# A change to a kernel

A Trainium2 kernel in raw Bass. Each change is traced through the code before it is run; then its result is given, and at the end why.

## The inputs

From the reference program:

~~~python
kernel_name = 'mk_macaron_d4_jaxref_r8_4f9ed2'
~~~

The reference program's inputs, by name, type and shape:

~~~text
L0_attn_x: float32 [4, 256, 256]
L0_attn_w_qkv: float32 [256, 768]
L0_attn_w_out: float32 [256, 256]
L0_attn_ln_scale: float32 [16]
L0_attn_ln_bias: float32 [16]
L0_ffn_lut: float32 [16]
L0_ffn_gate_idx: int32 [688, 256]
L0_ffn_up_idx: int32 [688, 256]
L0_ffn_down_idx: int32 [256, 688]
L1_attn_freqs: float32 [256, 32, 2]
L1_attn_wq_w: float32 [2048, 256]
L1_attn_wq_b: float32 [2048]
L1_attn_wkv_a_w: float32 [64, 256]
L1_attn_wkv_b_w: float32 [4096, 64]
L1_attn_norm_w: float32 [64]
L1_attn_out_w: float32 [256, 2048]
L1_attn_out_b: float32 [256]
L1_ffn_W_router: float32 [256, 8]
L1_ffn_We_gate: float32 [8, 256, 176]
L1_ffn_We_up: float32 [8, 256, 176]
L1_ffn_We_down: float32 [8, 176, 256]
L1_ffn_Ws_gate: float32 [256, 352]
L1_ffn_Ws_up: float32 [256, 352]
L1_ffn_Ws_down: float32 [352, 256]
L2_attn_Wq: float32 [256, 2048]
L2_attn_Wk: float32 [256, 2048]
L2_attn_Wv: float32 [256, 2048]
L2_attn_Wa: float32 [256, 16]
L2_attn_ba: float32 [16]
L2_attn_Wb: float32 [256, 16]
L2_attn_bb: float32 [16]
L2_attn_Wg: float32 [256, 2048]
L2_attn_Wo: float32 [2048, 256]
L2_attn_qcw: float32 [2048, 4]
L2_attn_qcb: float32 [2048]
L2_attn_kcw: float32 [2048, 4]
L2_attn_kcb: float32 [2048]
L2_attn_vcw: float32 [2048, 4]
L2_attn_vcb: float32 [2048]
L2_attn_ln_w: float32 [128]
L2_attn_ln_b: float32 [128]
L2_ffn_gate_w: float32 [64, 256]
L2_ffn_gate_up_proj: float32 [64, 256, 192]
L2_ffn_down_proj: float32 [64, 96, 256]
L2_ffn_shared_gate_w: float32 [192, 256]
L2_ffn_shared_up_w: float32 [192, 256]
L2_ffn_shared_down_w: float32 [256, 192]
L3_attn_wq: float32 [256, 256]
L3_attn_wk: float32 [256, 64]
L3_attn_wv: float32 [256, 64]
L3_attn_wo: float32 [256, 256]
L3_attn_wiq: float32 [256, 16]
L3_attn_wik: float32 [256, 16]
L3_attn_cwa: float32 [16]
L3_attn_cwb: float32 [16]
L3_ffn_w_up_q: int32 [1024, 256]
L3_ffn_w_up_scale: float32 [1024, 4]
L3_ffn_b_up: float32 [1024]
L3_ffn_w_up_lora_a: float32 [256, 16]
L3_ffn_w_up_lora_b: float32 [16, 1024]
L3_ffn_w_down_q: int32 [256, 1024]
L3_ffn_w_down_scale: float32 [256, 16]
L3_ffn_b_down: float32 [256]
L3_ffn_w_down_lora_a: float32 [1024, 16]
L3_ffn_w_down_lora_b: float32 [16, 256]
~~~

## The kernel

This version passes the check below. Parts that the changes do not touch are left out, as marked.

~~~python
import math
from contextlib import ExitStack
import concourse.bass as bass
from concourse import mybir
ALU = mybir.AluOpType
ACT = mybir.ActivationFunctionType
F32 = mybir.dt.float32
I32 = mybir.dt.int32
BF16 = mybir.dt.bfloat16
AX_X = mybir.AxisListType.X
AX_XY = mybir.AxisListType.XY
P = 128
BATCH, SEQ, D = 4, 256, 256
TOKENS = BATCH * SEQ
TILES = TOKENS // P
KC = D // P
HALF = 512
HALVES = TOKENS // HALF
# ... lines 19 to 24 left out
class Stage:
    def __init__(self, nc, name):
        self.nc, self.name, self.ctx, self.sems = nc, name, ExitStack(), []
        self.seen = nc.next_id()
    def __enter__(self):
        return self
    def sb(self, name, shape, dt=F32):
        return self.ctx.enter_context(self.nc.sbuf_tensor(f"{self.name}_{name}_{self.seen}", shape, dt))
    def ps(self, name, shape, dt=F32):
        return self.ctx.enter_context(self.nc.psum_tensor(f"{self.name}_{name}_{self.seen}", shape, dt))
    def sem(self, name):
        s = self.nc.alloc_semaphore(f"{self.name}_{name}_{self.seen}")
        self.sems.append(s)
        return s
# ... lines 39 to 49 left out
        def sb(name, shape, dt=F32):
            return ctx.enter_context(nc.sbuf_tensor(name, shape, dt))
        self.x = sb("x", [P, TILES, D])
        self.xnT = sb("xnT", [P, KC, TOKENS])
        self.ident = sb("ident", [P, P])
        self.ident_bf16 = sb("ident_bf16", [P, P], BF16)
        self.ones = sb("ones", [P, P])
        self.before = sb("before", [P, P])
        self.upto = sb("upto", [P, P])
        self.after = sb("after", [P, P])
# ... lines 60 to 80 left out
def start_stage(nc, core, x_in):
    with Stage(nc, "start") as st:
# ... lines 83 to 91 left out
        def _(pool):
            pool.memset(core.ident[:], 0.0).then_inc(filled, 1)
# ... lines 94 to 111 left out
def norm_stage(nc, core, kept=None, prefetch=None, x_loaded=None):
    with Stage(nc, "norm") as st:
# ... lines 114 to 132 left out
        def _(dve):
            for t in range(TILES):
                if x_loaded is not None and t % 2 == 0:
# ... lines 136 to 146 left out
            for h in range(HALVES):
# ... lines 148 to 150 left out
        def _(act):
            act.wait_ge(mean_var_done, TILES)
            act.activation(sd[:], mean_var[:, :, 1], ACT.Sqrt, bias=core.norm_eps[:]).then_inc(sd_done, 1)
            for h in range(HALVES):
                act.wait_ge(turned, KC * per_half * (h + 1))
                act.copy(core.xnT[:, 0, h * HALF:(h + 1) * HALF], turn[:, 0, h, :])
        @block.tensor
        def _(pe):
            for i in range(WARM):
                pe.matmul(turn[:, i % KC, (i // KC) % HALVES, :], core.ident[:], core.zeros[:, 0:HALF],
                          start=True, stop=True)
            for t in range(TILES):
                pe.wait_ge(xn_ready, t + 1)
                for c in range(KC):
                    pe.transpose(turn[:, c, t // per_half, (t % per_half) * P:(t % per_half + 1) * P],
                                 xn[:, t, c * P:(c + 1) * P], core.ident[:]).then_inc(turned, 1)
# ... lines 167 to 173 stand in the diff
        gate = [st.sb(f"gate{h}", [F0, HALF]) for h in range(HALVES)]
        hidden = [st.sb(f"hidden{b}", [F0, TOKENS]) for b in range(2)]
        sums = st.sb("sums", [P, KC, TOKENS])
        ps_gate = [st.ps(f"ps_gate{h}", [P, HALF]) for h in range(HALVES)]
        ps_up = [st.ps(f"ps_up{h}", [P, HALF]) for h in range(HALVES)]
        ps_down = [[st.ps(f"ps_down{c}{h}", [P, HALF]) for h in range(HALVES)] for c in range(KC)]
        turn_banks = (ps_gate[0], ps_up[0], ps_gate[1], ps_up[1])
        up_done = st.sem("up_done")
        silu_done = st.sem("silu_done")
        hidden_ready = st.sem("hidden_ready")
        down_done = st.sem("down_done")
        sums_ready = [st.sem(f"sums_ready{c}") for c in range(KC)]
        turned = st.sem("turned")
        block = st.block()
        @block.tensor
        def _(pe):
            def up(u):
                for h in range(HALVES):
                    if u > 0:
                        pe.wait_ge(hidden_ready, 2 * (u - 1) + h + 1)
                    for g, bank in ((0, ps_gate[h]), (1, ps_up[h])):
                        for c in range(KC):
                            at = (2 * c + g) * F0
                            mm = pe.matmul(bank[0:F0, :], w[:, u, at:at + F0],
                                           core.xnT[:, c, h * HALF:(h + 1) * HALF],
                                           start=(c == 0), stop=(c == KC - 1))
                    mm.then_inc(up_done, 1)
# ... lines 201 to 209 stand in the diff
            up(0)
            for u in range(1, UNITS0):
                up(u)
                down(u - 1)
            down(UNITS0 - 1)
            pe.wait_ge(hidden_ready, 2 * UNITS0)
            for q, bank in enumerate(turn_banks):
                for c in range(KC):
                    pe.wait_ge(sums_ready[c], q // 2 + 1)
                for r in range(2):
                    t = 2 * q + r
                    for c in range(KC):
                        tr = pe.transpose(bank[:, (r * KC + c) * P:(r * KC + c + 1) * P],
                                          sums[:, c, t * P:(t + 1) * P], core.ident[:])
                tr.then_inc(turned, 1)
        @block.scalar
        def _(act):
            for u in range(UNITS0):
                for h in range(HALVES):
                    act.wait_ge(up_done, 2 * u + h + 1)
                    if u > 0:
                        act.wait_ge(hidden_ready, 2 * (u - 1) + h + 1)
                    act.activation(gate[h][:], ps_gate[h][0:F0, :], ACT.Silu).then_inc(silu_done, 1)
            for h in range(HALVES):
                act.wait_ge(down_done, UNITS0 + h)
                act.copy(sums[:, 0, h * HALF:(h + 1) * HALF], ps_down[0][h][:]).then_inc(sums_ready[0], 1)
        @block.vector
        def _(dve):
            def mix(u):
                for h in range(HALVES):
                    dve.wait_ge(silu_done, 2 * u + h + 1)
                    if u >= 2:
                        dve.wait_ge(down_done, u - 1)
                    dve.tensor_tensor(hidden[u % 2][:, h * HALF:(h + 1) * HALF], gate[h][:], ps_up[h][0:F0, :],
                                      ALU.mult).then_inc(hidden_ready, 1)
            for u in range(UNITS0):
                mix(u)
            for h in range(HALVES):
                dve.wait_ge(down_done, UNITS0 + h)
                dve.tensor_copy(sums[:, 1, h * HALF:(h + 1) * HALF], ps_down[1][h][:]).then_inc(sums_ready[1], 1)
            for q, bank in enumerate(turn_banks):
# ... lines 251 to 289 stand in the diff
        down_done = st.sem("down_done")
# ... lines 291 to 296 stand in the diff
            sp.wait_ge(zeroed, 1)
            for u in range(UNITS0):
                sp.dma_start(idx[:, u, 0:IN0], in_idx[u]).then_inc(idx_loaded[u], 16)
                sp.dma_start(idx[0:F0, u, IN0:N], out_idx[u]).then_inc(idx_loaded[u], 16)
            if idle is not None:
                idle(sp)
# ... lines 303 to 351 stand in the diff
                for r in range(2):
                    t = 2 * q + r
                    for c in range(KC):
                        tr = pe.transpose(bank[:, (r * KC + c) * P:(r * KC + c + 1) * P],
                                          sums[:, c, t * P:(t + 1) * P], core.ident[:])
# ... lines 357 to 436 stand in the diff
            for q, bank in enumerate(turn_banks):
                dve.wait_ge(turned, q + 1)
                part = core.x[:, 2 * q:2 * q + 2, :].rearrange("p t d -> p (t d)")
                dve.scalar_tensor_tensor(out=part, in0=bank[:], scalar=0.5, in1=part, op0=ALU.mult, op1=ALU.add)
HEAD = 16
HALF_HEAD = HEAD // 2
HEADS = D // HEAD
class AttentionWeights:
    def __init__(self, nc, ctx, name, columns):
        def sb(tensor, shape):
            return ctx.enter_context(nc.sbuf_tensor(f"{name}_{tensor}", shape, F32))
        self.w_qkv = sb("w_qkv", [P, KC, columns])
        self.angle = sb("angle", [P, 2, 2, HALF_HEAD])
        self.w_out = sb("w_out", [P, KC, D])
# ... lines 451 to 456 left out
def rope_qkv_stage(nc, core, name, held, heads, qk, v_cols, v_view):
    N = heads * HEAD
    with Stage(nc, name) as st:
        w, angle, loaded = held.w_qkv, held.angle, held.qkv_loaded
        raw = [st.sb(f"raw{b}", [P, N]) for b in range(2)]
        by_cos = [st.sb(f"by_cos{b}", [P, N]) for b in range(2)]
        by_sin = [st.sb(f"by_sin{b}", [P, N]) for b in range(2)]
# ... lines 464 to 489 left out
        def _(act):
            for t in range(TILES):
# ... lines 492 to 495 left out
                act.copy(raw[t % 2][:], ps_qk[t % 2][:, 0:N]).then_inc(raw_ready, 1)
# ... lines 497 to 530 left out
def turn_stage(nc, core, name, src, chunks, dst, affine=None):
    with Stage(nc, name) as st:
        columns = st.sb("columns", [P, 2])
        loaded = st.sem("loaded")
        banks = [st.ps(f"bank{b}", [P, 4, P]) for b in range(4)]
# ... lines 536 to 538 left out
        if affine is not None:
            @block.sync
            def _(sp):
                sp.dma_start(columns[:], affine).then_inc(loaded, 16)
# ... lines 543 to 551 left out
        def _(act):
            if affine is not None:
                act.wait_ge(loaded, 16)
            for t in range(0, TILES, 2):
                act.wait_ge(turned, t + 1)
                out, bank = dst[:, :, t * P:(t + 1) * P], banks[t % 4][:, 0:chunks, :]
                if affine is None:
                    act.copy(out, bank).then_inc(copied[0], 1)
# ... lines 560 to 574 left out
def project_stage(nc, core, name, oT, held):
    with Stage(nc, name) as st:
        w, loaded = held.w_out, held.out_loaded
        banks = [st.ps(f"bank{q}", [P, 2, D]) for q in range(4)]
# ... lines 579 to 594 left out
def l0_head_norm_stage(nc, core, qk):
    PER = 2
    STEPS = TILES // PER
    ROWS = PER * 2 * HEADS
    with Stage(nc, "head_norm") as st:
# ... lines 600 to 638 left out
        def _(act):
            for s in range(STEPS):
# ... lines 641 to 645 left out
                act.activation(sd[s][:], spread[s][:], ACT.Sqrt, bias=core.norm_eps[:],
                               scale=1.0 / HEAD).then_inc(sd_ready, 1)
def l0_attention(nc, core, held, head_rows, affine):
    WIDE = 32
    GROUP = P // HEAD
    ROWS = P // WIDE
    with ExitStack() as ctx:
        def sb(name, shape):
            return ctx.enter_context(nc.sbuf_tensor(f"l0a_{name}", shape, F32))
        v1 = sb("v1", [P, TILES, HEADS, WIDE])
        qkT = sb("qkT", [P, 2 * KC, TOKENS])
        with nc.sbuf_tensor("l0a_qk", [P, TILES, 2 * D], F32) as qk:
# ... lines 658 to 662 left out
        with Stage(nc, "l0_heads") as st:
            own = st.sb("own", [P, GROUP])
            own_k = [st.sb(f"own_k{i}", [P, ROWS, TOKENS]) for i in range(2)]
            NB = 3
# ... lines 667 to 686 left out
            PAIRS = BATCH * HEADS // 2
# ... lines 688 to 748 left out
            def _(act):
                def take(m):
# ... lines 751 to 753 left out
                    act.copy(raw[m % 2][:], ps_o[:, 0:SEQ]).then_inc(raw_ready, 1)
# ... lines 755 to 764 left out
            def _(dve):
                def normalise(m):
# ... lines 767 to 773 left out
                    at = ROWS * HEAD * group
# ... lines 775 to 807 left out
        def sb(tensor, shape):
            return ctx.enter_context(nc.sbuf_tensor(f"{name}_{tensor}", shape, F32))
# ... lines 810 to 827 left out
def l1_experts_stage(nc, core, name, t, xn, rows, results, held, idle):
    E = EXPERTS1
# ... lines 830 to 835 left out
    with Stage(nc, name) as st:
# ... lines 837 to 842 left out
        keep = st.sb("keep", [P, TILES, E], BF16)
        ones = st.sb("ones", [P, E])
        spare = st.sb("spare", [P, 1])
# ... lines 846 to 848 left out
        full = st.sb("full", [P, E, TILES])
# ... lines 850 to 871 left out
        gate = [st.sb(f"gate{b}", [P, EXPERT1]) for b in range(2)]
        hidden = [st.sb(f"hidden{b}", [P, EXPERT1]) for b in range(2)]
# ... lines 874 to 910 left out
        hidden_ready = st.sem("hidden_ready")
# ... lines 912 to 936 left out
        def _(pool):
            pool.memset(logit[:, :, E:], LARGEST).then_inc(padded, 1)
            pool.iota(twice[:], pattern=[[TOP1 * P, TILES]], base=0, channel_multiplier=TOP1).then_inc(const_step, 1)
            pool.memset(keep[:], 1.0).then_inc(const_step, 1)
# ... lines 941 to 944 left out
            pool.memset(keep[:, :, 0:1], 0.0).then_inc(const_ready, 1)
            pool.tensor_copy(starts_f32[:], starts[:]).then_inc(const_ready, 1)
            pool.tensor_copy(tile_no_f32[:], tile_no[:]).then_inc(const_ready, 1)
            for k, source in enumerate((xn, xn_second)):
                pool.tensor_scalar(source[:, :, D], twice[:], float(k) - NOWHERE, None, ALU.add).then_inc(rows_ready, 1)
# ... lines 950 to 966 left out
        def _(pe):
# ... lines 968 to 976 left out
            def shared_out_of(n):
# ... lines 978 to 980 left out
                for r in range(2):
                    at = slice((2 * n + r) * P, (2 * n + r + 1) * P)
# ... lines 983 to 1013 left out
            def down(i, expert):
                pe.wait_ge(h_ready, i + 1)
                if i >= 2:
                    pe.wait_ge(e_ready, i - 1)
                for j in range(2):
                    mm = pe.matmul(bank_e[i % 2][:, 0, :], hiddenT[i % 2][:, j, :],
                                   w_out[:, bass.ds(expert, 1), j, :].rearrange("p a d -> p (a d)"),
                                   start=(j == 0), stop=(j == 1))
                mm.then_inc(e_filled, 1)
# ... lines 1023 to 1085 left out
        def _(dve):
# ... lines 1087 to 1141 left out
            for s in range(SHARED):
                h, u = s // UNITS1, s % UNITS1
                at = slice(h * HALF, (h + 1) * HALF)
# ... lines 1145 to 1159 left out
            for n in range(TILES // 2):
                dve.wait_ge(shared_down, n + 1)
                part = core.x[:, 2 * n:2 * n + 2, :]
# ... lines 1163 to 1165 left out
            def take_x(i):
# ... lines 1167 to 1171 left out
                if i % CHUNK == 0:
                    chunk = chunks[i // CHUNK]
                    at = slice(chunk.start, chunk.stop)
# ... lines 1175 to 1199 left out
LATENT = 64
# ... lines 1201 to 1206 left out
        def sb(name, shape):
            return ctx.enter_context(nc.sbuf_tensor(f"l1w_{name}", shape, F32))
        self.wa = sb("wa", [P, KC, LATENT])
        self.gain = sb("gain", [P, LATENT])
        self.columns = sb("columns", [P, 3, HEADS1])
# ... lines 1212 to 1226 left out
def l1_latent_stage(nc, core, wt, lat, latT, q_fold, q_bias, o_fold):
    SCALE = 1.0 / float(DH1) ** 0.5
    with Stage(nc, "latent") as st:
# ... lines 1230 to 1237 left out
        ps = st.ps("ps", [P, TILES, LATENT])
        turn = st.ps("turn", [P, HALVES, HALF])
        ps_bias = st.ps("ps_bias", [P, PAIRS1, 2])
        fold = [st.ps(f"fold{i}", [P, HALF]) for i in range(4)]
# ... lines 1242 to 1274 left out
        def _(pe):
# ... lines 1276 to 1283 left out
            for g in range(4):
                for i in range(2):
                    p = 2 * g + i
                    for c in range(KC):
                        for e in range(2):
                            h = 2 * p + e
                            at = (i * KC + c) * P + e * LATENT
# ... lines 1291 to 1313 left out
        def _(act):
# ... lines 1315 to 1325 left out
            for e in range(2):
                rows = slice(e * LATENT, (e + 1) * LATENT)
# ... lines 1328 to 1332 left out
        def _(dve):
# ... lines 1334 to 1347 left out
            for e in range(2):
                rows = slice(e * LATENT, (e + 1) * LATENT)
# ... lines 1350 to 1352 left out
            for e in range(2):
                rows = slice(e * LATENT, (e + 1) * LATENT)
# ... lines 1355 to 1367 left out
def wide_project_stage(nc, core, name, oT, project, early, heads, l3):
    w_up, w_down, up_q, up_scale, up_a, up_b, down_q, down_scale, down_a, down_b = l3
    with Stage(nc, name) as st:
# ... lines 1371 to 1380 left out
        banks = [st.ps(f"bank{q}", [P, 2, D]) for q in range(4)]
        ranks = [st.ps(f"rank{i}", [P, HALF]) for i in range(4)]
        projected = st.sem("projected")
        taken = st.sem("taken")
# ... lines 1385 to 1387 left out
        up_done = st.sem("up_done")
# ... lines 1389 to 1469 left out
        banks = [st.ps(f"bank{q}", [P, 2, D]) for q in range(4)]
# ... lines 1471 to 1497 left out
        def sb(name, shape):
            return ctx.enter_context(nc.sbuf_tensor(f"l1a_{name}", shape, F32))
# ... lines 1500 to 1508 left out
            mask = st.sb("mask", [P, 2 * P])
            logit = [st.sb(f"logit{i}", [P, 3 * P]) for i in range(4)]
            shift = st.sb("shift", [P, 4, 2])
# ... lines 1512 to 1521 left out
            mask_ready = st.sem("mask_ready")
# ... lines 1523 to 1689 left out
TAPS = 4
CHUNKS2 = SEQ // P
LOG_BEFORE, LOG_UPTO, B, NEG_B, NEG_BG, TO_END, FROM_START = range(7)
COLUMNS = 7
# ... lines 1694 to 1701 left out
        upto = st.sb("upto", [P, HEADS2, TILES])
        sums = st.sb("sums", [P, 3, TILES, HEADS2])
        rows = st.sb("rows", [P, P])
        ps = st.ps("ps", [P, TILES, 2 * HEADS2])
        banks = [st.ps(f"bank{i}", [P, HALF]) for i in range(4)]
# ... lines 1707 to 1719 left out
        taken = st.sem("taken")
# ... lines 1721 to 1791 left out
        p, more = h + 1, h + 1 < HEADS2
# ... lines 1793 to 1819 left out
def l2_heads_stage(nc, core, w_heads, conv_heads, table, rows, ln_w, ln_b, oT, w, spare, project):
# ... lines 1821 to 1826 left out
    PAIR = 2 * P + BK
    SY = BATCH
    S = range(SY)
# ... lines 1830 to 1845 left out
        gate = [spare[1][:, b * CHUNKS3 // 2:(b + 1) * CHUNKS3 // 2, :].rearrange("p c d -> p (c d)") for b in range(2)]
# ... lines 1847 to 1863 left out
        on = st.sb("on", [P, TILES, DH2])
# ... lines 1865 to 1869 left out
        bank = [[st.ps(f"bank{c}{i}", [P, SY, P]) for i in range(3)] for c in range(2)]
# ... lines 1871 to 1894 left out
        def columns(h, k, c):
            return table[:, h, k, :].rearrange("p (s c) -> p c s", c=CHUNKS2)[:, c, :]
# ... lines 1897 to 2157 left out
            def silu(p, which):
                act.wait_ge(conv_step, conv_count(p, which, TAPS - 2))
                if which == V:
                    if p >= 1:
                        act.wait_ge(filled["b12"], nth["b12", "v", p - 1])
                elif p >= 2:
                    act.wait_ge(filled["b12"], nth["b12", "qs", p - 2])
                act.activation(feat[which][p % 2][:], taps[which][:].rearrange("p s n -> p (s n)"), ACT.Silu)\
                    .then_inc(feat_ready[which], 1)
# ... lines 2167 to 2497 left out
def l2_attention(nc, core, rows, w_gates, b_gates, w_heads, conv_heads, ln_w, ln_b, w_out, l3):
    with ExitStack() as ctx:
# ... lines 2500 to 2502 left out
        with nc.sbuf_tensor("l2a_table", [P, HEADS2, COLUMNS, TILES], F32) as table:
# ... lines 2504 to 2506 left out
def l2_experts_stage(nc, core, name, t, xn, results, cleared, held):
    E, S = EXPERTS2, CAPACITY2
    EG = HALF // S
    GROUPS = E // EG
    PAIRS = EG // 2
# ... lines 2512 to 2516 left out
    with Stage(nc, name) as st:
# ... lines 2518 to 2520 left out
        shift = st.sb("shift", [P, TILES])
# ... lines 2522 to 2524 left out
        keep = st.sb("keep", [P, TILES, E], BF16)
# ... lines 2526 to 2529 left out
        slot = st.sb("slot", [P, S], BF16)
# ... lines 2531 to 2546 left out
        gate = st.sb("gate", [P, PAIRS, F2])
        hidden = [st.sb(f"hidden{b}", [P, PAIRS, F2]) for b in range(2)]
# ... lines 2549 to 2563 left out
        ROWS = P // PAIRS
# ... lines 2565 to 2597 left out
        hidden_ready = st.sem("hidden_ready")
# ... lines 2599 to 2614 left out
        def _(sp):
# ... lines 2616 to 2630 left out
            rows = results.rearrange("(t p k) d -> t p k d", p=P, k=TOP2)
# ... lines 2632 to 2673 left out
        def _(pe):
# ... lines 2675 to 2683 left out
            def shared_out_of(n):
# ... lines 2685 to 2689 left out
                for r in range(2):
                    at = slice((2 * n + r) * P, (2 * n + r + 1) * P)
# ... lines 2692 to 2749 left out
            def down(g):
                pe.wait_ge(h_ready, g + 1)
                for i in range(2):
                    if g >= 1:
                        pe.wait_ge(eo_ready, 2 * (g - 1) + i + 1)
                    for q in range(2):
                        for j in range(2):
                            e = 4 * i + 2 * q + j
                            mm = pe.matmul(bank_e[i][BOTH[j], q, :], hiddenT[g % 2][:, e * S:(e + 1) * S],
                                           w_out[g % SETS][:, e, :], start=True, stop=True)
                    mm.then_inc(e_filled, 1)
# ... lines 2761 to 2811 left out
        def _(act):
# ... lines 2813 to 2817 left out
            for s in range(UNITS):
                h, u = s // SHARED2, s % SHARED2
                at = slice(h * HALF, (h + 1) * HALF)
                banks = shared_banks[s % 2]
# ... lines 2822 to 2832 left out
            for g in range(GROUPS):
# ... lines 2834 to 2847 left out
                for i in range(2):
                    act.wait_ge(e_filled, 2 * g + i + 1)
                    act.copy(eo[b][:, 2 * i:2 * i + 2, :], bank_e[i][:]).then_inc(eo_ready, 1)
# ... lines 2851 to 2856 left out
        def _(dve):
# ... lines 2858 to 2863 left out
            def one_hot(g, q):
# ... lines 2865 to 2868 left out
                for i in range(0, TILES, TILES // pieces):
                    some = slice(i, i + TILES // pieces)
                    dve.tensor_tensor(hot[g % 2][:, q, some],
                                      slot[:].unsqueeze(1).unsqueeze(1).broadcast_to([P, TILES // pieces, 2, S]),
                                      slot_of[:, some, e:e + 2].unsqueeze(3).broadcast_to([P, TILES // pieces, 2, S]),
                                      ALU.is_equal).then_inc(hot_ready, 1)
# ... lines 2875 to 2916 left out
            dve.tensor_scalar(shift[:], best[:, :, PADS], -1.0, None, ALU.mult).then_inc(shift_ready, 1)
# ... lines 2918 to 2920 left out
            dve.tensor_scalar(chosen[:], marked[:, :, 0:E], -LARGEST, None, ALU.is_equal).then_inc(chosen_ready, 1)
# ... lines 2922 to 2940 left out
            def add_shared(n):
                dve.wait_ge(shared_down, n + 1)
                part = core.x[:, 2 * n:2 * n + 2, :]
# ... lines 2944 to 2950 left out
            for g in range(GROUPS):
                for i in range(2):
# ... lines 2953 to 2955 left out
                    dve.tensor_tensor(hidden[g % 2][:, 2 * i:2 * i + 2, :], gate[:, 2 * i:2 * i + 2, :],
                                      up_of[i][:, :, F2:], ALU.mult).then_inc(hidden_ready, 1)
# ... lines 2958 to 2975 left out
            for s in range(UNITS):
                h, u = s // SHARED2, s % SHARED2
                at = slice(h * HALF, (h + 1) * HALF)
# ... lines 2979 to 3000 left out
def l1_ffn(nc, core, name, t, n, idle=None):
# ... lines 3002 to 3004 left out
        norm_stage(nc, core, xn, prefetch=held.load)
# ... lines 3006 to 3010 left out
        norm_stage(nc, core, xn, prefetch=held.load)
# ... lines 3012 to 3021 left out
def l3_ffn_stage(nc, core, name, w_up, w_down, b_up, b_down, idle=None, out=None):
    with Stage(nc, name) as st:
        bias = st.sb("bias", [P, CHUNKS3])
        row = st.sb("row", [P, D])
        hidden = st.sb("hidden", [P, CHUNKS3, TOKENS])
        NB = 4
        ps_up = [st.ps(f"ps_up{i}", [P, HALF]) for i in range(NB)]
        ps_down = [st.ps(f"ps_down{i}", [P, 2, D]) for i in range(4)]
        loaded = st.sem("loaded")
        up_done = st.sem("up_done")
# ... lines 3032 to 3036 left out
        added = st.sem("added")
# ... lines 3038 to 3040 left out
        def _(sp):
            sp.dma_start(bias[:], b_up).then_inc(loaded, 16)
# ... lines 3043 to 3045 left out
            if out is not None:
                for q in range(4):
                    sp.wait_ge(added, q + 1)
# ... lines 3049 to 3052 left out
        def _(pe):
            for f in range(CHUNKS3):
                for h in range(HALVES):
# ... lines 3056 to 3061 left out
                    mm.then_inc(up_done, 1)
# ... lines 3063 to 3069 left out
        def _(act):
            act.wait_ge(loaded, 32)
            for f in range(CHUNKS3):
                act.wait_ge(up_done, HALVES * f + 1)
                act.activation(hidden[:, f, 0:HALF], ps_up[HALVES * f % NB][:], ACT.Relu,
                               bias=bias[:, f:f + 1]).then_inc(first_half, 1)
        @block.vector
        def _(dve):
# ... lines 3078 to 3082 left out
            for f in range(CHUNKS3):
                dve.wait_ge(up_done, HALVES * f + 2)
# ... lines 3085 to 3087 left out
            for q in range(4):
                dve.wait_ge(down_done, 2 * q + 2)
                part = core.x[:, 2 * q:2 * q + 2, :]
                dve.scalar_tensor_tensor(out=part, in0=ps_down[q][:], scalar=0.5, in1=part,
                                         op0=ALU.mult, op1=ALU.add).then_inc(added, 1)
def l3_attention(nc, core, held, head_rows, window, pool_w):
    SCALE = 1.0 / float(HEAD) ** 0.5
    GROUP = P // HEAD
    with ExitStack() as ctx:
        def sb(name, shape):
            return ctx.enter_context(nc.sbuf_tensor(f"l3a_{name}", shape, F32))
# ... lines 3099 to 3104 left out
        with Stage(nc, "l3_heads") as st:
            taste = st.sb("taste", [P, 2, HEAD])
            rows = st.sb("rows", [P, GROUP])
            inside = st.sb("inside", [P, 2, P])
            diagonal = st.sb("diagonal", [P, P])
            term = [st.sb(f"term{b}", [P, 2, KV3, HEAD]) for b in range(2)]
# ... lines 3111 to 3116 left out
            both = st.sb("both", [P, TILES, 2, KV3])
# ... lines 3118 to 3129 left out
            ps_w = st.ps("ps_w", [P, HALF])
# ... lines 3131 to 3135 left out
            term_ready = st.sem("term_ready")
# ... lines 3137 to 3143 left out
            w_ready = st.sem("w_ready")
# ... lines 3145 to 3175 left out
            def _(sp):
                sp.dma_start(taste[:], pool_w.partition_broadcast(P)).then_inc(loaded, 16)
                sp.dma_start(rows[:], head_rows).then_inc(loaded, 16)
# ... lines 3179 to 3236 left out
            def _(act):
# ... lines 3238 to 3243 left out
                for t in range(TILES):
# ... lines 3245 to 3247 left out
                    act.activation(e[t % 2][:], z[t % 2][:], ACT.Exp, scale=SCALE).then_inc(e_ready, 1)
# ... lines 3249 to 3262 left out
            def _(pool):
# ... lines 3264 to 3266 left out
                for t in range(TILES):
                    pool.wait_ge(w_ready, 1)
# ... lines 3269 to 3271 left out
            def _(dve):
# ... lines 3273 to 3278 left out
                for t in range(TILES):
                    if t >= 2:
                        dve.wait_ge(logit_ready, t - 1)
                    dve.tensor_tensor(term[t % 2][:], keys(t).unsqueeze(1).broadcast_to([P, 2, KV3, HEAD]),
                                      taste[:].unsqueeze(2).broadcast_to([P, 2, KV3, HEAD]), ALU.mult)\
                        .then_inc(term_ready, 1)
                    dve.wait_ge(term_ready, t + 1)
# ... lines 3286 to 3300 left out
                dve.tensor_scalar(w[:], w[:], 0.5, None, ALU.mult).then_inc(w_ready, 1)
                dve.wait_ge(w_ready, 1)
# ... lines 3303 to 3312 left out
                def shift(t):
# ... lines 3314 to 3338 left out
def build(nc, t, out):
    with ExitStack() as ctx:
        core = Core(nc, ctx)
        start_stage(nc, core, t["x"])
        with nc.sbuf_tensor("l0_w", [P, UNITS0, IN0 + D], F32) as w:
# ... lines 3344 to 3362 left out
        w_up = ctx.enter_context(nc.sbuf_tensor("l3_w_up", [P, KC, HIDDEN3], F32))
        w_down = ctx.enter_context(nc.sbuf_tensor("l3_w_down", [P, CHUNKS3, D], F32))
# ... lines 3365 to 3370 left out
        norm_stage(nc, core)
        l3_ffn_stage(nc, core, "l3_ffn_a", w_up, w_down, t["l3_bias_up"], t["l3_bias_down"],
                     idle=lambda sp: held.load(sp, t["l3_qkv"], t["angles"], t["l3_wo"]))
        norm_stage(nc, core)
        l3_attention(nc, core, held, t["head_rows"], t["l3_window"], t["l3_pool"])
        norm_stage(nc, core)
        l3_ffn_stage(nc, core, "l3_ffn_b", w_up, w_down, t["l3_bias_up"], t["l3_bias_down"], out=out)
def kernel(**inputs):
    import numpy as np
    import concourse.bacc as bacc
    from concourse.bass_utils import run_bass_kernel_spmd
    def arr(name):
        return np.asarray(inputs[name])
    def in_units(gate, up, units, f):
        g = gate.reshape(KC, P, units, f)
# ... lines 3386 to 3392 stand in the diff
        "l0_in_idx": in_units(filled_up(arr("L0_ffn_gate_idx")).T, filled_up(arr("L0_ffn_up_idx")).T, UNITS0, F0)
        .reshape(UNITS0, P, IN0),
        "l0_out_idx": filled_up(arr("L0_ffn_down_idx").T).reshape(UNITS0, F0, D),
    }
    inv = (1.0 / np.float32(10000.0) ** (np.arange(0, HEAD, 2, dtype=np.float32) / HEAD)).astype(np.float32)
    theta = np.arange(SEQ, dtype=np.float32)[:, None] * inv[None, :]
    a["angles"] = np.stack([np.cos(theta), np.sin(theta)], 1).astype(np.float32).reshape(2, P, 2, HALF_HEAD)\
        .transpose(1, 0, 2, 3)
    a["head_rows"] = np.kron(np.eye(P // HEAD), np.ones((HEAD, 1))).astype(np.float32)
    a["l0_qkv"] = arr("L0_attn_w_qkv")
    a["l0_affine"] = np.tile(np.stack([arr("L0_attn_ln_scale"), arr("L0_attn_ln_bias")], axis=1), (P // HEAD, 1))
    a["l0_wo"] = arr("L0_attn_w_out")
    a["l1_in_w"] = np.concatenate([arr("L1_ffn_We_gate"), arr("L1_ffn_We_up")], axis=2)\
        .reshape(EXPERTS1, KC, P, HIDDEN1).transpose(2, 0, 1, 3)
    a["l1_out_w"] = arr("L1_ffn_We_down").reshape(EXPERTS1, 2, PART1, D).transpose(2, 0, 1, 3)
    def filled_out(w, axis):
        return np.concatenate([w, np.zeros([UNITS1 * F1 - SHARED1 if i == axis else n
                                            for i, n in enumerate(w.shape)], w.dtype)], axis=axis)
    a["l1_shared_in_w"] = in_units(*(filled_out(arr(f"L1_ffn_Ws_{k}"), 1) for k in ("gate", "up")), UNITS1, F1).transpose(1, 0, 2, 3, 4)
# ... lines 3412 to 3416 left out
    turns = np.repeat(arr("L1_attn_freqs")[:HEADS1], 2, axis=1)
    still = np.tile(np.array([1.0, 0.0], np.float32), (HEADS1, DH1 - ROPE1, 1))
    a["l1_columns"] = np.concatenate([arr("L1_attn_wq_b").reshape(HEADS1, DH1, 1),
                                      np.concatenate([still, turns], axis=1)], axis=2).transpose(1, 2, 0)
# ... lines 3421 to 3475 left out
~~~

## The check

Each version is built for the chip and then run in the instruction-level simulator with its race detector on. The run must end, and the outputs must be finite and agree with the reference within bounds. A version can fail by a data race, a semaphore race, a deadlock, NaN or inf, wrong values, a read of memory that it has not written, or a refusal by the build. The simulator fills memory that was never written with NaN and refuses most reads of bytes that still belong to an earlier tile. The race detector takes semaphore waits and drains, with what follows from them, as order. Queue order serves between TensorE's matmuls and transposes, except in the row-tile case below; on another engine it does not order a compute instruction's write after an earlier compute instruction's read, whatever the distance. It also counts as data races, when nothing orders them, two engines on one PSUM bank and 32-partition quadrant, reads included; two matmuls from different row tiles of one tiling mode into one bank and quadrant; and two Pool instructions in which different Q7 cores both read or both write the same 16 partitions, the cores being counted from each operand's start partition. A wait on an engine's compute instruction covers its earlier compute instructions. Most reads of SBUF or PSUM bytes last written under another tensor's name are refused, padding included.

## Change 1, to the kernel above

~~~diff
--- before.py
+++ after.py
@@ -167,7 +167,7 @@
 LUT = 16
 INTER0 = 688
 F0, UNITS0 = 115, 6
-NO_ENTRY = LUT
+PADDING = 0
 IN0 = KC * 2 * F0
 def l0_ffn_stage(nc, core, name, w):
     with Stage(nc, name) as st:
@@ -201,9 +201,10 @@
             def down(u):
                 for h in range(HALVES):
                     pe.wait_ge(hidden_ready, 2 * u + h + 1)
+                    rows = min(F0, INTER0 - u * F0)
                     for c in range(KC):
-                        mm = pe.matmul(ps_down[c][h][:], w[0:F0, u, IN0 + c * P:IN0 + (c + 1) * P],
-                                       hidden[u % 2][:, h * HALF:(h + 1) * HALF],
+                        mm = pe.matmul(ps_down[c][h][:], w[0:rows, u, IN0 + c * P:IN0 + (c + 1) * P],
+                                       hidden[u % 2][0:rows, h * HALF:(h + 1) * HALF],
                                        start=(u == 0), stop=(u == UNITS0 - 1))
                     if h == 1 or u == UNITS0 - 1:
                         mm.then_inc(down_done, 1)
@@ -251,39 +252,59 @@
                 dve.wait_ge(turned, q + 1)
                 part = core.x[:, 2 * q:2 * q + 2, :].rearrange("p t d -> p (t d)")
                 dve.scalar_tensor_tensor(out=part, in0=bank[:], scalar=0.5, in1=part, op0=ALU.mult, op1=ALU.add)
+LEAVES = LUT // 2
+def folded_bits(entry):
+    first = abs(entry - (LUT - 1) / 2)
+    second = abs(first - LUT / 4)
+    third = abs(second - LUT / 8)
+    return entry >= LUT // 2, first < LUT / 4, second < LUT / 8, third < LUT / 16
+def l0_joins():
+    live = list(range(LEAVES))
+    joins = []
+    for bit in (2, 1, 0):
+        kept = []
+        for a, b in zip(live[0::2], live[1::2]):
+            into, taken = (b, a) if folded_bits(2 * a)[bit] else (a, b)
+            joins.append((bit, into, taken))
+            kept.append(into)
+        live = kept
+    return joins, live[0]
 def l0_decode_ffn_stage(nc, core, name, w, lut, in_idx, out_idx, idle=None):
     N = IN0 + D
-    FIRST = ((0, 1), (2,), (3, 4), (5,), (6, 7), (8,), (9, 10), (11,), (12, 13), (14, 15))
-    OTHERS = ((0, 1), (2, 3, 4), (5, 6), (7, 8, 9), (10, 11), (12, 13), (14, 15))
-    SLOTS = 5
-    def operands(u):
-        return OTHERS if u else FIRST
-    def upto(u):
-        return len(FIRST) + (u - 1) * len(OTHERS) if u else 0
-    def parts_of(u):
-        return (range(0, 3), range(3, 5), range(5, 7)) if u else (range(0, 4), range(4, 7), range(7, 10))
+    PART = N // 2
+    STEPS = 2 * UNITS0
+    JOINS, ROOT = l0_joins()
+    PER_BIT = [sum(bit == n for bit, _, _ in JOINS) for n in range(3)]
+    TALL, HIGH, OUTER = range(3)
+    def rows_of(u):
+        return min(F0, INTER0 - u * F0)
     with Stage(nc, name) as st:
         gate = st.sb("gate", [F0, HALF])
         hidden = [st.sb(f"hidden{b}", [F0, TOKENS]) for b in range(2)]
         sums = st.sb("sums", [P, KC, TOKENS])
         table = st.sb("table", [P, LUT])
+        flips = st.sb("flips", [P, LEAVES], I32)
+        shift = st.sb("shift", [P, 6])
         idx = st.sb("idx", [P, UNITS0, N], I32)
-        term = [st.sb(f"term{b}", [P, N]) for b in range(SLOTS)]
-        second = [st.sb(f"second{b}", [P, N]) for b in range(2)]
+        fold = [st.sb(f"fold{i}", [P, PART]) for i in range(3)]
+        odd = [st.sb(f"odd{b}", [P, PART], I32) for b in range(2)]
+        leaf = [st.sb(f"leaf{k}", [P, PART]) for k in range(LEAVES - 1)]
         ps_gate = st.ps("ps_gate", [P, HALF])
         ps_up = st.ps("ps_up", [P, HALF])
-        ps_w = [st.ps(f"ps_w{i}", [P, HALF]) for i in range(2)]
+        ps_mask = [st.ps(f"ps_mask{i}", [P, HALF]) for i in range(2)]
         ps_down = [[st.ps(f"ps_down{c}{h}", [P, HALF]) for h in range(HALVES)] for c in range(KC)]
-        turn_banks = (ps_gate, ps_up, *ps_w)
-        columns = (slice(0, HALF), slice(HALF, N))
+        turn_banks = (ps_gate, ps_up, *ps_mask)
+        mask_of = {OUTER: ps_mask[0], HIGH: ps_mask[1], TALL: ps_mask[0]}
         zeroed = st.sem("zeroed")
+        shifts_ready = st.sem("shifts_ready")
         table_loaded = st.sem("table_loaded")
+        flips_ready = st.sem("flips_ready")
         idx_loaded = [st.sem(f"idx_loaded{u}") for u in range(UNITS0)]
-        looked_up = st.sem("looked_up")
-        term_ready = st.sem("term_ready")
-        term_summed = st.sem("term_summed")
-        added = st.sem("added")
-        w_ready = st.sem("w_ready")
+        folded = st.sem("folded")
+        odd_ready = st.sem("odd_ready")
+        mask_ready = [st.sem(f"mask_ready{bit}") for bit in range(3)]
+        leaf_ready = st.sem("leaf_ready")
+        joined = st.sem("joined")
         up_done = st.sem("up_done")
         silu_done = st.sem("silu_done")
         hidden_ready = st.sem("hidden_ready")
@@ -291,6 +312,17 @@
         sums_ready = [st.sem(f"sums_ready{c}") for c in range(KC)]
         turned = st.sem("turned")
         block = st.block()
+        middle, quarter, eighth, above_tall, above_high, above_outer = (shift[:, i:i + 1] for i in range(6))
+        def columns(v):
+            return slice(v % 2 * PART, (v % 2 + 1) * PART)
+        def leaf_of(v, k):
+            return w[:, v // 2, columns(v)] if k == ROOT else leaf[k - (k > ROOT)][:]
+        def mask(bit):
+            return mask_of[bit][:, 0:PART]
+        def joined_by(v, bit=0):
+            return len(JOINS) * v + sum(PER_BIT[bit:])
+        def banks(u, h):
+            return ps_mask if (u, h) == (UNITS0 - 1, 1) else (ps_gate, ps_up)
         @block.sync
         def _(sp):
             sp.dma_start(table[:], lut.partition_broadcast(P)).then_inc(table_loaded, 16)
@@ -303,49 +335,37 @@
         @block.gpsimd
         def _(pool):
             pool.memset(idx[64:P, :, IN0:N], 0).then_inc(zeroed, 1)
+            pool.wait_ge(zeroed, 1)
+            for column, value in ((middle, -(LUT - 1) / 2), (quarter, -LUT / 4), (eighth, -LUT / 8),
+                                  (above_tall, 1 - LUT / 2), (above_high, LUT / 4 + 0.5), (above_outer, LUT / 8 + 0.5)):
+                pool.memset(column, value).then_inc(shifts_ready, 1)
         @block.tensor
         def _(pe):
-            def decode(u, part):
-                for m in parts_of(u)[part]:
-                    n = upto(u) + m
-                    if m == 0 and u >= 1:
-                        pe.wait_ge(w_ready, 2 * u)
-                    pe.wait_ge(term_ready, n + 1)
-                    for bank, at in zip(ps_w, columns):
-                        mm = pe.matmul(bank[:, 0:at.stop - at.start], core.ident[:], term[n % SLOTS][:, at],
-                                       start=(m == 0), stop=(m == len(operands(u)) - 1))
-                    mm.then_inc(term_summed, 1)
             def up(u, h):
-                pe.wait_ge(w_ready, 2 * (u + 1))
-                if 2 * u + h >= 1:
+                pe.wait_ge(joined, joined_by(2 * u + 1))
+                if 2 * u + h >= 1 and banks(u, h) is not ps_mask:
                     pe.wait_ge(hidden_ready, 2 * u + h)
-                for g, bank in ((0, ps_gate), (1, ps_up)):
+                for g, bank in enumerate(banks(u, h)):
                     for c in range(KC):
                         at = (2 * c + g) * F0
                         mm = pe.matmul(bank[0:F0, :], w[:, u, at:at + F0], core.xnT[:, c, h * HALF:(h + 1) * HALF],
                                        start=(c == 0), stop=(c == KC - 1))
                 mm.then_inc(up_done, 1)
             def down(u, h):
+                rows = rows_of(u)
                 pe.wait_ge(hidden_ready, 2 * u + h + 1)
                 for c in range(KC):
-                    mm = pe.matmul(ps_down[c][h][:], w[0:F0, u, IN0 + c * P:IN0 + (c + 1) * P],
-                                   hidden[u % 2][:, h * HALF:(h + 1) * HALF],
+                    mm = pe.matmul(ps_down[c][h][:], w[0:rows, u, IN0 + c * P:IN0 + (c + 1) * P],
+                                   hidden[u % 2][0:rows, h * HALF:(h + 1) * HALF],
                                    start=(u == 0), stop=(u == UNITS0 - 1))
                 mm.then_inc(down_done, 1)
-            for part in range(3):
-                decode(0, part)
             for u in range(UNITS0):
-                more = u + 1 < UNITS0
                 up(u, 0)
-                if more:
-                    decode(u + 1, 0)
+                if u > 0:
+                    down(u - 1, 1)
                 up(u, 1)
-                if more:
-                    decode(u + 1, 1)
                 down(u, 0)
-                if more:
-                    decode(u + 1, 2)
-                down(u, 1)
+            down(UNITS0 - 1, 1)
             for q, bank in enumerate(turn_banks):
                 for c in range(KC):
                     pe.wait_ge(sums_ready[c], q // 2 + 1)
@@ -357,80 +377,118 @@
                 tr.then_inc(turned, 1)
         @block.scalar
         def _(act):
-            def keep(u):
-                act.wait_ge(term_summed, upto(u + 1))
-                for bank, at in zip(ps_w, columns):
-                    act.copy(w[:, u, at], bank[:, 0:at.stop - at.start]).then_inc(w_ready, 1)
-            keep(0)
+            def fold_index(v):
+                if v % 2 == 0:
+                    act.wait_ge(idx_loaded[v // 2], 32)
+                if v > 0:
+                    act.wait_ge(mask_ready[HIGH], v)
+                act.activation(fold[0][:], idx[:, v // 2, columns(v)], ACT.Abs, bias=middle).then_inc(folded, 1)
+                act.wait_ge(folded, 3 * v + 1)
+                if v > 0:
+                    act.wait_ge(mask_ready[OUTER], v)
+                act.activation(fold[1][:], fold[0][:], ACT.Abs, bias=quarter).then_inc(folded, 1)
+                act.wait_ge(folded, 3 * v + 2)
+                if v > 0:
+                    act.wait_ge(odd_ready, v)
+                act.activation(fold[2][:], fold[1][:], ACT.Abs, bias=eighth).then_inc(folded, 1)
+            def make_odd(v):
+                act.wait_ge(folded, 3 * v + 3)
+                if v >= 2:
+                    act.wait_ge(leaf_ready, LEAVES * (v - 1))
+                act.activation(odd[v % 2][:], fold[2][:], ACT.Copy, bias=-0.5 - LUT / 16).then_inc(odd_ready, 1)
+            def make_mask(v, bit):
+                if bit == OUTER:
+                    act.wait_ge(folded, 3 * v + 2)
+                    if v > 0:
+                        act.wait_ge(joined, joined_by(v - 1))
+                    act.activation(mask(bit), fold[1][:], ACT.Relu, bias=above_outer, scale=-1.0)\
+                        .then_inc(mask_ready[bit], 1)
+                elif bit == HIGH:
+                    act.wait_ge(folded, 3 * v + 1)
+                    if v > 0:
+                        act.wait_ge(joined, joined_by(v - 1, HIGH))
+                    act.activation(mask(bit), fold[0][:], ACT.Relu, bias=above_high, scale=-1.0)\
+                        .then_inc(mask_ready[bit], 1)
+                else:
+                    act.wait_ge(joined, joined_by(v, OUTER))
+                    act.activation(mask(bit), idx[:, v // 2, columns(v)], ACT.Relu, bias=above_tall)\
+                        .then_inc(mask_ready[bit], 1)
+            def silu(u, h):
+                act.wait_ge(up_done, 2 * u + h + 1)
+                if 2 * u + h >= 1:
+                    act.wait_ge(hidden_ready, 2 * u + h)
+                act.activation(gate[:], banks(u, h)[0][0:F0, :], ACT.Silu).then_inc(silu_done, 1)
+            act.wait_ge(shifts_ready, 6)
+            fold_index(0)
+            make_odd(0)
+            for v in range(2):
+                make_mask(v, OUTER)
+                make_mask(v, HIGH)
+                fold_index(v + 1)
+                make_odd(v + 1)
+                make_mask(v, TALL)
             for u in range(UNITS0):
                 for h in range(HALVES):
-                    act.wait_ge(up_done, 2 * u + h + 1)
-                    if 2 * u + h >= 1:
-                        act.wait_ge(hidden_ready, 2 * u + h)
-                    act.activation(gate[:], ps_gate[0:F0, :], ACT.Silu).then_inc(silu_done, 1)
-                if u + 1 < UNITS0:
-                    keep(u + 1)
+                    v = 2 * (u + 1) + h
+                    if v < STEPS:
+                        make_mask(v, OUTER)
+                        make_mask(v, HIGH)
+                    if v + 1 < STEPS:
+                        fold_index(v + 1)
+                        make_odd(v + 1)
+                    silu(u, h)
+                    if v < STEPS:
+                        make_mask(v, TALL)
             for h in range(HALVES):
                 act.wait_ge(down_done, 2 * (UNITS0 - 1) + h + 1)
                 act.copy(sums[:, 0, h * HALF:(h + 1) * HALF], ps_down[0][h][:]).then_inc(sums_ready[0], 1)
         @block.vector
         def _(dve):
-            lookups = [0]
-            inner = [0]
-            sums_made = []
-            def look_up(u, j, out):
-                lookups[0] += 1
-                dve.tensor_scalar(out, idx[:, u, :], float(j), table[:, j:j + 1], ALU.is_equal, ALU.mult)\
-                    .then_inc(looked_up, 1)
-            def make_terms(u, part):
-                if part == 0:
-                    dve.wait_ge(idx_loaded[u], 32)
-                for m in parts_of(u)[part]:
-                    n = upto(u) + m
-                    slot = term[n % SLOTS]
-                    if n >= SLOTS:
-                        dve.wait_ge(term_summed, n - SLOTS + 1)
-                    entries = operands(u)[m]
-                    if len(entries) == 1:
-                        j = entries[0]
-                        dve.tensor_scalar(slot[:], idx[:, u, :], float(j), table[:, j:j + 1], ALU.is_equal, ALU.mult)\
-                            .then_inc(term_ready, 1)
+            def make_leaves(v):
+                dve.wait_ge(odd_ready, v + 1)
+                if v > 0:
+                    dve.wait_ge(joined, joined_by(v - 1))
+                for k in range(LEAVES):
+                    set_entry = 2 * k if folded_bits(2 * k)[3] else 2 * k + 1
+                    other = 4 * k + 1 - set_entry
+                    dve.tensor_scalar(leaf_of(v, k).bitcast(I32), odd[v % 2][:], flips[:, k:k + 1],
+                                      table[:, other:other + 1].bitcast(I32), ALU.bitwise_and, ALU.bitwise_xor)\
+                        .then_inc(leaf_ready, 1)
+            def join(v, wanted):
+                for n, (bit, into, taken) in enumerate(JOINS):
+                    if bit != wanted:
                         continue
-                    look_up(u, entries[0], slot[:])
-                    for j in entries[1:]:
-                        spare = second[len(sums_made) % 2]
-                        if len(sums_made) >= 2:
-                            dve.wait_ge(*sums_made[-2])
-                        look_up(u, j, spare[:])
-                        dve.wait_ge(looked_up, lookups[0])
-                        if j != entries[1]:
-                            dve.wait_ge(*sums_made[-1])
-                        if j == entries[-1]:
-                            dve.tensor_tensor(slot[:], slot[:], spare[:], ALU.add).then_inc(term_ready, 1)
-                            sums_made.append((term_ready, n + 1))
-                        else:
-                            dve.tensor_tensor(slot[:], slot[:], spare[:], ALU.add).then_inc(added, 1)
-                            inner[0] += 1
-                            sums_made.append((added, inner[0]))
+                    dve.wait_ge(mask_ready[bit], v + 1)
+                    if bit == OUTER:
+                        dve.wait_ge(leaf_ready, LEAVES * v + max(into, taken) + 1)
+                    else:
+                        made = [m for m, (_, x, _) in enumerate(JOINS[:n]) if x in (into, taken)]
+                        dve.wait_ge(joined, len(JOINS) * v + max(made) + 1)
+                    dve.copy_predicated(leaf_of(v, into), mask(bit).bitcast(I32), leaf_of(v, taken)).then_inc(joined, 1)
             def mix(u, h):
                 dve.wait_ge(silu_done, 2 * u + h + 1)
                 if u >= 2:
                     dve.wait_ge(down_done, 2 * (u - 2) + h + 1)
-                dve.tensor_tensor(hidden[u % 2][:, h * HALF:(h + 1) * HALF], gate[:], ps_up[0:F0, :], ALU.mult)\
+                dve.tensor_tensor(hidden[u % 2][:, h * HALF:(h + 1) * HALF], gate[:], banks(u, h)[1][0:F0, :], ALU.mult)\
                     .then_inc(hidden_ready, 1)
             dve.wait_ge(table_loaded, 16)
-            for part in range(3):
-                make_terms(0, part)
+            entries = table[:].bitcast(I32).rearrange("p (k two) -> p k two", two=2)
+            dve.tensor_tensor(flips[:], entries[:, :, 0], entries[:, :, 1], ALU.bitwise_xor).then_inc(flips_ready, 1)
+            dve.wait_ge(flips_ready, 1)
+            for v in range(2):
+                make_leaves(v)
+                for bit in (OUTER, HIGH, TALL):
+                    join(v, bit)
             for u in range(UNITS0):
-                more = u + 1 < UNITS0
-                if more:
-                    make_terms(u + 1, 0)
-                mix(u, 0)
-                if more:
-                    make_terms(u + 1, 1)
-                mix(u, 1)
-                if more:
-                    make_terms(u + 1, 2)
+                for h in range(HALVES):
+                    v = 2 * (u + 1) + h
+                    if v < STEPS:
+                        make_leaves(v)
+                        join(v, OUTER)
+                    mix(u, h)
+                    if v < STEPS:
+                        join(v, HIGH)
+                        join(v, TALL)
             for h in range(HALVES):
                 dve.wait_ge(down_done, 2 * (UNITS0 - 1) + h + 1)
                 dve.tensor_copy(sums[:, 1, h * HALF:(h + 1) * HALF], ps_down[1][h][:]).then_inc(sums_ready[1], 1)
@@ -3386,7 +3444,7 @@
         u = up.reshape(KC, P, units, f)
         return np.stack([g, u], axis=3).transpose(2, 1, 0, 3, 4)
     def filled_up(idx):
-        return np.concatenate([idx, np.full((UNITS0 * F0 - INTER0, D), NO_ENTRY, idx.dtype)])
+        return np.concatenate([idx, np.full((UNITS0 * F0 - INTER0, D), PADDING, idx.dtype)])
     a = {
         "x": arr("L0_attn_x").reshape(TOKENS, D),
         "lut": arr("L0_ffn_lut"),
~~~

### Trace

1. Hunks in order.
- Constants: `NO_ENTRY` becomes `PADDING = 0`.
- `l0_ffn_stage.down`: contraction cut to `rows`; touches `w`, `hidden`, `ps_down`.
- Helpers `folded_bits`, `l0_joins`. New tiles `flips`, `shift`, `fold[3]`, `odd[2]`, `leaf[7]`. `ps_w` becomes `ps_mask`. New semaphores `shifts_ready`, `flips_ready`, `folded`, `odd_ready`, `mask_ready[3]`, `leaf_ready`, `joined`.
- `columns`, `leaf_of`, `mask`, `joined_by`, `banks`.
- Pool: six `shift` memsets. PE: `decode` and the `w_ready` waits go; `up` waits on `joined`; order changes.
- ACT: folds, odd, masks, silu. DVE: leaves, joins, mix.
- Host: padding index 0.

2. Sizes. IN0 = 460, N = 716, PART = 358, STEPS = 12. PSUM holds 2 + 2 + 4 = 8 banks; a mask is 1432 bytes of a 2 KiB bank. SBUF: 12 × 1432 = 17184 bytes replace 7 × 2864 = 20048, so use falls. `rows` is 115 for u < 5 and 688 − 575 = 113 for u = 5. The two padded hidden rows now decode to `lut[0]`, are finite, and both `down` functions leave them out.

3. Join tree. Leaf k holds entries 2k, 2k+1. Bit 2 is true for entries 2–5 and 10–13. Pairs: (0,1): entry 0 false, join (2,0,1). (2,3): entry 4 true, (2,3,2). (4,5): (2,4,5). (6,7): entry 12 true, (2,7,6). Bit 1 is true for 4–11: (0,3) gives (1,0,3); (4,7), entry 8 true, gives (1,7,4). Bit 0: (0,0,7). ROOT = 0. PER_BIT = [1,2,4], so `joined_by(v,OUTER)` = 7v+4, HIGH 7v+6, default 7v+7.

4. Mask values. `fold[0]` = |i−7.5|, `fold[1]` = |fold0−4|, `fold[2]` = |fold1−2|. OUTER: relu(2.5 − fold1); fold1 of 0.5, 1.5 gives 2, 1; 2.5, 3.5 gives 0. HIGH: relu(4.5 − fold0); 3.5 gives 1, 4.5 gives 0. TALL: relu(i − 7); 7 gives 0, 8 gives 1. Odd: fold2 − 1.5 is −1 (all ones in I32) for 0.5 and 0 for 1.5. Entry 5: fold 2.5, 1.5, 0.5; odd −1; leaf 2 has `set_entry` 5, `other` 4; (flips & −1) ^ t4 = t5. OUTER moves leaf 2 into 3, HIGH 3 into 0, TALL is 0: t5. Entry 12: fold 4.5, 0.5, 1.5; odd 0; leaf 6: third of 12 is false, `set_entry` 13, `other` 12; into 7 by OUTER, HIGH 0, TALL copies 7 into 0: t12. One doubt: can a false mask be −0.0, nonzero after `.bitcast(I32)`? The zero inputs are −2.5 + 2.5 and 7 − 7, which give +0.0. For negative inputs the Trainium skill does not say which sign Relu's zero has; this stays a small risk.

5. First writes. `idx[:, u, IN0:N]`: the memset covers partitions 64–127, the DMA after `sp.wait_ge(zeroed, 1)` covers 0–114, so all are written; `idx_loaded >= 32` carries that order to ACT. `shift`: six memsets after `pool.wait_ge(zeroed, 1)`, read after `shifts_ready >= 6`. All six start at partition 0 and write disjoint columns, so each core writes its own partitions. `flips` follows `table_loaded` and precedes `flips_ready`. `w` is written whole as leaf 0, both column halves, 128 partitions.

6. ACT overwrites of `fold`. `fold[0]` is read by the second fold and the HIGH mask; `fold_index(v)` waits `mask_ready[HIGH] >= v`, which covers both. `fold[1]` is read by the third fold and OUTER of v−1, both earlier than HIGH of v−1 and so covered. `fold[2]` waits `odd_ready >= v`. `make_mask(v)` precedes `fold_index(v+1)` in both loops, so it reads step v's data. `odd[v%2]` waits `leaf_ready >= 8(v−1)`: the leaves of v−2 are done (v = 2: 8; v = 11: 80).

7. Mask banks, ACT write against DVE read. OUTER(v) into `ps_mask[0]` waits 7v, after the TALL join of v−1. TALL(v) waits 7v+4, after the OUTER joins. HIGH(v) into `ps_mask[1]` waits 7(v−1)+6. Each join waits `mask_ready[bit] >= v+1`. No two engines share a mask bank unordered. `joined` counts in DVE order OUTER, HIGH, TALL, which equals n order.

8. DVE leaves and joins. `make_leaves(v)` waits 7v, closing the overwrite of leaves read by joins. OUTER join (3,2) waits 8v+4. Join n = 4 (0,3): `made` = [0,1], waits 7v+2. n = 5 (7,4): [2,3], 7v+4. n = 6 (0,7): max 5, 7v+6. The last join brings `joined` to 84. `copy_predicated` has one PSUM input and one SBUF input from partition 0. The Trainium skill, "DVE: scalar operands, raw-bit mode, write accounting and state across instructions", states that AND/XOR are exact in raw-bit mode, that 4-byte pointer scalars arrive as raw bits, and that two pointer scalars must share a dtype; both are I32.

9. PE reads of `w`. `up(u,h)` waits 7(2u+1)+7 = 14u+14: u = 0 14, u = 5 84. Columns 0–459 span both halves, and both are joined. `down(u)` comes after that wait. DVE writes other units' bytes meanwhile.

10. `ps_gate`/`ps_up`. `up` waits `hidden_ready >= 2u+h`: the previous mix is done, and that mix waited on its silu. Silu reads the gate bank, mix the up bank. `gate` is rewritten after `hidden_ready >= 2u+h`. The exception is (5,1), into `ps_mask` with no hidden wait: `joined >= 84` follows every join and through them every mask write. Silu(5,1) waits `up_done >= 12` and `hidden_ready >= 11`. Closed by `joined_by(11)`.

11. `hidden`. `down_done` order is still (0,0), (0,1), (1,0), …, (5,1). Mix(2,0) waits 1, mix(2,1) waits 2, mix(5,1) waits 8, the down of (3,1). The `sums` copies wait 11 and 12, on different banks per engine.

12. Transposes. q = 0, 1 write `ps_gate`, `ps_up`, last read by silu and mix of (5,0); `down(5,0)` waited `hidden_ready >= 11`. q = 2, 3 write `ps_mask`, read by (5,1); `down(5,1)` waited 12. In `l0_ffn_stage` only `rows` changes.

13. Cycles. Prologue: ACT OUTER(0), HIGH(0), fold(1), odd(1), then TALL(0) needs `joined` 4, which DVE gives from leaves(0) and OUTER(0). OUTER(1) needs 7, reached after TALL(0). odd(2) needs 8 leaves, done. u = 0, h = 0, v = 2: OUTER needs 14; odd(3) needs 16 leaves; silu(0,0) needs `up(0,0)`, which needs 14. DVE: leaves(2), OUTER joins to 18, mix(0,0), HIGH joins, then the TALL join; ACT's TALL(2) needs 18, reached before mix. h = 1: OUTER(3) needs 21; silu(0,1) needs `up(0,1)`, which needs mix(0,0). `up(1,0)` needs 28, after mix(0,1) and TALL(3), neither needing later PE work. `down(0,1)` needs hidden 2. u = 4, h = 1: v = 11, no fold; 84 is reached. u = 5 has only silu and mix. No cycle forms.

14. Legality. `Abs` and `Relu` take pointer biases; the `Copy` bias is an immediate. PSUM writes are F32. I32 input and output on ACT and the I32 PSUM predicate are new forms whose acceptance the Trainium skill does not say.

15. Weighing. No race, unwritten read or cycle was found, and two traced entries decode exactly. The riskiest new access is `up(5,1)` writing `ps_mask`, closed by `pe.wait_ge(joined, joined_by(2 * u + 1))`. Remaining possibilities: a refusal of a new operand form, then wrong values from a −0.0 mask. A pass is expected.

Verdict before the run: it passes the check (chance of passing: 77 in 100).

### Result

The version passed the check. It also gave the right result on a Trainium2 chip.

## Why change 1 passed

A near version failed with a data race:

~~~text
RaceCondition: Serialization hazard (Pool instruction with Q7 core 0 writing SBUF partitions 64-79 then Pool instruction with Q7 core 4 writing SBUF partitions 64-79): the earlier instruction is Pool instruction #21 and engine Pool is only synchronized with Pool instructions through #20 when the current instruction issues; two Q7 cores both reading, or both writing, the same 16 SBUF partitions at the same time can corrupt data and hang the Pool engine (seen on trn2 hardware). Make the Pool engine wait for the earlier instruction's completion before it issues the current one.
Earlier instruction:
[cut]
~~~

From that version to this one:

~~~diff
--- before.py
+++ after.py
@@ -336,4 +336,5 @@
         def _(pool):
             pool.memset(idx[64:P, :, IN0:N], 0).then_inc(zeroed, 1)
+            pool.wait_ge(zeroed, 1)
             for column, value in ((middle, -(LUT - 1) / 2), (quarter, -LUT / 4), (eighth, -LUT / 8),
                                   (above_tall, 1 - LUT / 2), (above_high, LUT / 4 + 0.5), (above_outer, LUT / 8 + 0.5)):
~~~

The narrowest place is the Pool block. `pool.memset(idx[64:P, :, IN0:N], 0)` stood alone there in the earlier kernel, so no second Pool instruction followed it in this block. The change puts six memsets of `shift` columns behind it.

The deciding rule comes from the message and the check: two Pool instructions in which different Q7 cores write the same 16 partitions are a race unless a wait or a drain orders them, and the cores are counted from each operand's start partition. The `idx` operand starts at partition 64, so core 0 writes partitions 64-79. A `shift` column starts at partition 0, so core 4 writes 64-79. That is the pair of cores in the near version's message. Instruction #21 is likely the `idx` memset and the later one likely the memset of `middle`; the text naming them is cut. Different tensors and bytes do not lift the hazard, which is real on trn2.

`pool.wait_ge(zeroed, 1)` holds the six memsets until the `idx` memset completes, and it is the one line that the near version lacks. The six need no wait among themselves: all start at partition 0, so the same core serves the same partitions each time, and they write disjoint columns. The Trainium skill, "GPSIMD Engine Reference", states that consecutive Pool instructions are no barrier between Q7 cores.

The trace in hindsight. One sentence of step 6 is false as written: `make_mask(v, TALL)` comes after `fold_index(v + 1)` in both loops, not before it. This does no harm, because that mask reads `idx` and not `fold`. Step 4 left out a third zero input, −4.5 + 4.5 in the HIGH mask, which also gives +0.0. Steps 7, 9, 10 and 13 closed the mask banks, the PE reads of `w`, `up(5,1)` and the cycles; their counts (7v+4, 7v+6, 14u+14, 84) recount. Step 5 quoted `pool.wait_ge(zeroed, 1)` and cleared the six memsets among themselves, but never compared their start partition 0 with the start 64 of the `idx` memset, so it did not say what that wait prevents. Step 15 therefore named `up(5,1)` as the riskiest access and left out the Pool pair. Steps 4 and 14 rested on open doubts: the build accepted the I32 operands on ACT and the I32 PSUM predicate, and the right result on the chip shows that the zero masks caused no wrong values on these inputs.

To carry over. When a change adds a Pool instruction next to another, compare the start partitions of their operands. Where they differ so that different Q7 cores both read or both write the same 16 partitions, look for a wait or a drain that covers the earlier instruction, even if the tensors are different.
